# A change to a kernel

A Trainium2 kernel in raw Bass. Each change is traced through the code before it is run; then its result is given, and at the end why.

## The inputs

From the reference program:

~~~python
kernel_name = 'mk_dlrm_tower_d1_rec_r8_b570c2'
~~~

The reference program's inputs, by name, type and shape:

~~~text
dense_ctx: float32 [1024, 16]
ids: int32 [1024, 40]
tbl_0: float32 [125000, 16]
tbl_1: float32 [125000, 16]
tbl_2: float32 [1000, 16]
tbl_3: float32 [125000, 16]
tbl_4: float32 [1250, 16]
tbl_5: float32 [125000, 16]
tbl_6: float32 [125000, 16]
tbl_7: float32 [12500, 16]
tbl_8: float32 [1000, 16]
tbl_9: float32 [12500, 16]
tbl_10: float32 [12500, 16]
tbl_11: float32 [1000, 16]
tbl_12: float32 [125000, 16]
tbl_13: float32 [12500, 16]
tbl_14: float32 [125000, 16]
tbl_15: float32 [125000, 16]
tbl_16: float32 [125000, 16]
tbl_17: float32 [1250, 16]
tbl_18: float32 [1250, 16]
tbl_19: float32 [1000, 16]
tbl_20: float32 [125000, 16]
tbl_21: float32 [1250, 16]
tbl_22: float32 [1000, 16]
tbl_23: float32 [1250, 16]
tbl_24: float32 [1250, 16]
tbl_25: float32 [125000, 16]
tbl_26: float32 [12500, 16]
tbl_27: float32 [12500, 16]
tbl_28: float32 [1250, 16]
tbl_29: float32 [125000, 16]
tbl_30: float32 [125000, 16]
tbl_31: float32 [125000, 16]
tbl_32: float32 [1000, 16]
tbl_33: float32 [1250, 16]
tbl_34: float32 [12500, 16]
tbl_35: float32 [1000, 16]
tbl_36: float32 [1000, 16]
tbl_37: float32 [1000, 16]
tbl_38: float32 [1000, 16]
tbl_39: float32 [1000, 16]
W_top1: float32 [400, 512]
b_top1: float32 [512]
W_top2: float32 [512, 256]
b_top2: float32 [256]
W_top3: float32 [256, 1]
L0_rec_k0: float32 [128, 40, 40]
L0_rec_k1: float32 [128, 128, 40]
L0_rec_k2: float32 [128, 128, 40]
~~~

## The kernel

This version passes the check below. Parts that the changes do not touch are left out, as marked.

~~~python
from contextlib import ExitStack
import concourse.bass as bass
from concourse import mybir
F32 = mybir.dt.float32
F32R = mybir.dt.float32r
I32 = mybir.dt.int32
ALU = mybir.AluOpType
ACT = mybir.ActivationFunctionType
AX = mybir.AxisListType
P = 128
M, D = 40, 16
BATCH = 1024
QC = 512
QB = QC // D
QUADS = BATCH // QB
BB = P // D
JB = QC // P
BLOCKS = QUADS * JB
TB = P // BB
PARTIES = [*((first, 2 * TB) for first in range(0, BLOCKS - 2 * TB, 2 * TB)),
           (BLOCKS - 2 * TB, TB), (BLOCKS - TB, TB)]
ENDS = [first + size for first, size in PARTIES]
PARTY = max(size for first, size in PARTIES)
PARTY_OF_BLOCK = [i for i, (first, size) in enumerate(PARTIES) for k in range(size)]
MC = QC // P
CHUNKS = M // MC
M1 = M + 1
UNITS = [(0, 0, QC // 2), (0, QC // 2, QC // 2), *((n, 0, QC) for n in range(1, QUADS))]
UNIT_OF_BLOCK = [v for v, (n, at, cols) in enumerate(UNITS) for j in range(cols // P)]
UNIT_OF_QUAD = [1, *range(2, QUADS + 1)]
PACK = P // QB
EACH = M // PACK
HALF_PACK, HALF_EACH = 2 * PACK, EACH // 2
TURNS = 3
GP = TURNS * M
GROUPS = (M // 2 + 1) // TURNS
FIRST = GROUPS
ROWS = M + M // 2
HALF_ROWS = M + M // 2 + M // 10
PAIRS = ((0, 2), (2, 4), (4, 6), (6, 7))
HALF_PARTS = (0, 2, 4, 7)
NA = [5] * BLOCKS
NA[2:10:2] = [4] * 4
NA[BLOCKS - 2:] = [6, 7]
ND = [CHUNKS - n for n in NA]
YA, YD = 2, 3
RING = 8
A_LIST = [(b, a) for b in range(BLOCKS) for a in range(NA[b])]
V_LIST = [(b, c) for b in range(BLOCKS) for c in range(ND[b])]
A_AT = {chunk: i for i, chunk in enumerate(A_LIST)}
V_AT = {chunk: i for i, chunk in enumerate(V_LIST)}
SUMS_BEFORE = [sum(max(n - 1, 0) for n in NA[:b]) for b in range(BLOCKS + 1)]
AHEAD = [CHUNKS - n for n in ND]
# ... lines 54 to 56 left out
LATE_SUMS = 5
def slots():
    out, at = [], 0
    for b in range(BLOCKS):
        ahead = A_LIST[at:at + AHEAD[b]]
        at += len(ahead)
        size = max(ND[b] + len(ahead), CHUNKS)
        row, v = [], 0
        for u in range(size):
            if v < -(-(u + 1) * ND[b] // size):
                row.append(("V", b, v))
                v += 1
            elif ahead:
                row.append(("A", *ahead.pop(0)))
            else:
                row.append(None)
        assert v == ND[b] and not ahead
        out.append(row)
    assert at == len(A_LIST)
    return out
SLOTS = slots()
_times = [b + a / NA[b] for b, a in A_LIST] + [BLOCKS]
GATHERS_AT = [min((QUADS - 2) * EACH, 3 + int(_t * EACH / JB) + min(int(_t / 2), EACH - 3)) for _t in _times]
FRONT = {"first": (-24,), "pair": (-20, -13, -6, 2), "layer1": (1, 3, 5, 7, 8, 10, 11), "scalars": (17,),
         "ec": (17,), "x1_high": (12,), "x1_low": (13,), "z1": (14,)}
FRONT_OF_2 = {"first": (1,), "pair": (3, 6, 9, 11), "layer1": (9, 11, 13, 15, 17, 19, 20), "scalars": (4,),
              "ec": (5,), "x1_high": (21,), "x1_low": (22,), "z1": (23,)}
FRONT_OF_3 = {"first": (-8,), "pair": (-6, -2, 2, 6), "layer1": (1, 3, 5, 7, 8, 10, 11), "scalars": (-3,),
              "ec": (-3,), "x1_high": (12,), "x1_low": (13,), "z1": (14,)}
FRONT_OF_4 = {**FRONT, "first": (-17,), "pair": (-15, -11, -6, 2)}
FRONT_OF_HALF = {"first": ((0, 5),), "pair": ((0, 6), (0, 7), (0, 8), (0, 9)),
                 "layer1": ((0, 9), (0, 10), (0, 10), (0, 11), (0, 11), (1, 0), (1, 0)), "scalars": ((0, 8),),
                 "ec": ((0, 9),), "x1_high": ((1, 1),), "x1_low": ((1, 2),), "z1": ((1, 3),)}
FRONT_OF_1 = {"first": ((1, 8),), "pair": ((1, 9), (2, 0), (2, 1), (2, 3)),
              "layer1": ((2, 2), (2, 3), (2, 4), (2, 6), (2, 7), (2, 9), (2, 9)), "scalars": ((2, 0),),
              "ec": ((2, 1),), "x1_high": ((2, 10),), "x1_low": ((3, 0),), "z1": ((3, 2),)}
FRONTS = {2: FRONT_OF_2, 3: FRONT_OF_3, 4: FRONT_OF_4}
GB = 2
GRAMS = BLOCKS // GB
HALF = P // 2
HB = BB // 2
TURNED_AT = GB * HB * M1
MERGE_AT, MERGE_LATE_AT = 1, 4
GRAM_PLACES = [(GB * n + 3, 7) for n in range(GRAMS - 1)]
GRAM_PLACES[0:2] = (4, 6), (6, 9)
GRAM_AT = {at: n for n, at in enumerate(GRAM_PLACES)}
L3_FROM, L3_PARTS = 29, 14
Z_AFTER = L3_FROM + L3_PARTS
def chunks_after(b, u):
    ended = sum(end <= b for end in ENDS[:-1])
    return ended - 1, (b - ENDS[ended - 1] + 1) * CHUNKS + u if ended else -1
def place(name, i, v):
    if v <= 2:
        return (FRONT_OF_HALF, FRONT_OF_1)[v - 1][name][i]
    n = v - 1
    return divmod((n - 1) * JB * CHUNKS + FRONTS.get(n, FRONT)[name][i], CHUNKS)
STEPS_AT = {}
for _name in FRONT:
    for _v in range(1, len(UNITS)):
        for _i in range(len(FRONT[_name])):
            STEPS_AT.setdefault(place(_name, _i, _v), []).append((_name, _i, _v))
def grams_before(at):
    return sum(gram < at for gram in GRAM_PLACES)
def front_steps(b, u):
    return STEPS_AT.get((b, u), ())
def cin_tower(nc, e_rows, e_half, dense_t, ids, base, table, w1, b1, w2, b2, w3, k0_first, k0_second, k1_t, k2_t, out):
    B = BATCH
    H1, H2 = w1.shape[1], w2.shape[1]
    F1, F2 = H1 // P, H2 // P
    DC = dense_t.shape[0]
    with ExitStack() as ctx:
        def sb(name, shape, dt=F32):
            return ctx.enter_context(nc.sbuf_tensor(name, shape, dt))
        def shared(name, shape):
            with nc.sbuf_tensor(name, shape, F32) as tensor:
                pass
            return tensor, sb(name + "_late", shape, F32R)
        def sem(name):
            return ctx.enter_context(nc.semaphore(name))
# ... lines 136 to 140 left out
        rotated = [rotated_even, rotated_odd]
# ... lines 142 to 144 left out
        ec = [sb(f"ec{i}", [P, JB, M]) for i in range(4)]
# ... lines 146 to 154 left out
        x2 = [sb(f"x2{i}", [P, P]) for i in range(2 * GB)]
        mask = sb("mask", [P, BB])
        ebd = [sb(f"ebd{i}", [P, JB, BB, M1]) for i in range(2)]
        G_all, G_late = shared("G", [P, M1 * PARTY * BB])
        k1_raw = G_all[:, 0:M * P]
        def G_of(i):
            size = PARTIES[i][1] * BB
            return G_all[:, 0:M1 * size].rearrange("p (m b) -> p m b", b=size)
# ... lines 163 to 169 left out
        CONTEXT_ROWS = [slice(32 * k, 32 * k + DC) for k in range(3)]
# ... lines 171 to 175 left out
        def pieces(buffer, first, count):
            return [buffer[:, k * QC:(k + 1) * QC] for k in range(first, first + count)]
        w1z_hi, w1z_lo = pieces(G_half, 3, 3), pieces(late_low[:].rearrange("p g c -> p (g c)"), 0, 3)
        relu = [*pieces(rotated_odd[:].rearrange("p g c -> p (g c)"), 6, 2),
                *pieces(G_all[:, M1 * TB * BB:2 * M1 * TB * BB], 9, 1)]
        context_split = G_half[:, 6 * QC:9 * QC]
        w1d_split, dense_split = context_split[:, 0:H1], context_split[:, H1:H1 + B]
        w2_hi, w2_lo = k1h[:, 0:F1 * H2], k1h[:, 2 * QC:2 * QC + F1 * H2]
        w3_hi, w3_lo = k1h[:, 4 * QC:4 * QC + F2], k1h[:, 4 * QC + F2:4 * QC + 2 * F2]
        z_hi = [pieces(G_half, 0, 3), pieces(k1h, 5, 3)]
        z_lo = [[z_low[i][:, half * QC:(half + 1) * QC] for i in range(3)] for half in range(2)]
        h_hi = {(half, 0): pieces(k1l, 1, F1) for half in range(2)}
        h_lo = {(half, 0): [*pieces(k1l, 1 + F1 + F2, 3), x1h[0][:]] for half in range(2)}
        h_hi[0, 1], h_lo[0, 1] = pieces(k1l, 1 + F1, F2), [x1l[0][:], x1h[1][:]]
        h_hi[1, 1], h_lo[1, 1] = pieces(k2_late, 0, F2), pieces(k2_late, F2, F2)
        hidden = (F1, F2, 1)
        JOBS = [(half, layer, f) for half, layer in ((0, 0), (0, 1), (1, 0), (1, 1), (0, 2), (1, 2))
                for f in range(hidden[layer])]
        PARTS = [job for job in JOBS if job[1] < 2]
        JOBS_FIRST, JOBS_NEXT = F1 - 1, F1
        y = partial[0:1, 0, :, :].rearrange("p k o -> p (k o)")
        def bank(name):
            return ctx.enter_context(nc.psum_tensor(name, [P, QC], F32))
        y_act = [bank(f"y_act{i}") for i in range(YA)]
        y_dve = [bank(f"y_dve{i}") for i in range(YD)]
        x1_ps, g_ps, f_ps = bank("x1_ps"), bank("g_ps"), bank("f_ps")
        k1_banks = [*y_act, *y_dve]
        mlp_banks = [f_ps, *y_act, *y_dve]
        ids_in, k0_in, k2_in, late_in = sem("ids_in"), sem("k0_in"), sem("k2_in"), sem("late_in")
        ids_first_in, w1_in = sem("ids_first_in"), sem("w1_in")
        k1_in = [sem(f"k1_in{part}") for part in range(CHUNKS // 2)]
        gathered = [sem(f"gathered{i}") for i in range(4)]
        stored = [sem(f"stored{i}") for i in range(3)]
        first_in = [sem(f"first_in{i}") for i in range(3)]
        groups_in = [sem(f"groups_in{i}") for i in range(2)]
        half_in = [sem(f"half_in{i}") for i in range(len(HALF_PARTS) - 1)]
        placed = [sem(f"placed{i}") for i in range(2)]
        out_done = sem("out_done")
        pool_const, ids_ready, sum_step = sem("pool_const"), sem("ids_ready"), sem("sum_step")
        context_cleared = sem("context_cleared")
        scalars_turned, l1_step, ya_ready, yd_ready = (
            sem("scalars_turned"), sem("l1_step"), sem("ya_ready"), sem("yd_ready"))
        g_done, z3_done, mlp_done = sem("g_done"), sem("z3_done"), sem("mlp_done")
        k1h_ready, k1_copied, first_copied, ec_ready, x1h_ready = (
            sem("k1h_ready"), sem("k1_copied"), sem("first_copied"), sem("ec_ready"), sem("x1h_ready"))
        scaled_ready, g_out, z_out, mlp_out, split_high = (
            sem("scaled_ready"), sem("g_out"), sem("z_out"), sem("mlp_out"), sem("split_high"))
        z2_out = sem("z2_out")
        k0_ready, k1l_ready, ebd_cleared, pair_ready = (
            sem("k0_ready"), sem("k1l_ready"), sem("ebd_cleared"), sem("pair_ready"))
        x1l_ready, z1_out, acc_step, x2_ready = sem("x1l_ready"), sem("z1_out"), sem("acc_step"), sem("x2_ready")
        split_low, h_high, h_low = sem("split_low"), sem("h_high"), sem("h_low")
        STORES, LOADS = 2, TURNS
        def lane(v, lanes):
            return lanes if v == 0 else UNITS[v][0] % lanes
        def gathered_count(v):
            n = UNITS[v][0]
            if v == 0:
                return 16 * HALF_EACH
            return 16 * (HALF_EACH if n % 3 == 0 else EACH) + 16 * EACH * (n // 3)
        def stored_count(v):
            return 16 * STORES * (1 if v == 0 else UNITS[v][0] // 2 + 1)
        def loaded_count(v):
            return 16 * LOADS * (1 if v == 0 else UNITS[v][0] // 2 + 1)
        def placed_count(n):
            return 16 * BB * (n // 2 + 1)
        def sums_count(b):
            return SUMS_BEFORE[b + 1]
        def used_count(i):
            b, a = A_LIST[i]
            return SUMS_BEFORE[b] + max(a, 1)
        def seeded_count(b):
            return MC * (V_AT[b, 0] + 1)
        def block_count(b):
            return MC * (V_AT[b, ND[b] - 1] + 1)
        LATE = 10 * 16
        K1_PARTS = CHUNKS // 2
        def e_rows_of(v):
            n, at, cols = UNITS[v]
            if v < 2:
                return e_half[v * HALF_ROWS:(v + 1) * HALF_ROWS, :]
            return e_rows[n * ROWS:(n + 1) * ROWS, :]
        def load_rows(engine, v, first_group, end_group, landed):
            n, at, cols = UNITS[v]
            for a in range(TURNS):
                dst = rotated[n % 2][a * M:(a + 1) * M, first_group:end_group, at:at + cols]
                rows = e_rows_of(v)
                row = 0 if first_group == FIRST else TURNS * first_group + a
                rows = rows[row:row + M, :]
                (down, _), (across, _) = rows.ap
                src = bass.AP(tensor=rows.tensor, offset=rows.offset,
                              ap=[[down, M], [TURNS * down, end_group - first_group], [across, cols]])
                engine.dma_start(dst, src).then_inc(landed, 16)
        block = ctx.enter_context(nc.Block())
        @block.sync
        def _(sp):
# ... lines 272 to 285 left out
            def load(v):
                n, at, cols = UNITS[v]
                sp.wait_ge(stored[lane(v, 2)], stored_count(v))
                if n >= 2:
                    sp.wait_ge(l1_step, GROUPS * (UNIT_OF_QUAD[n - 2] + 1))
                if v == 0:
                    for first, end, landed in zip(HALF_PARTS, HALF_PARTS[1:], half_in):
                        load_rows(sp, v, first, end, landed)
                else:
                    load_rows(sp, v, FIRST, FIRST + 1, first_in[lane(v, 2)])
                    load_rows(sp, v, 0, GROUPS, groups_in[lane(v, 2)])
            def place_diagonal(n):
                sp.wait_ge(ec_ready, UNIT_OF_QUAD[n] + 1)
                if n >= 2:
                    sp.wait_ge(g_done, JB // GB * (n - 1))
                for b in range(BB):
                    rows = slice(b * D, (b + 1) * D)
                    sp.dma_start(ebd[n % 2][rows, :, b, 0:M], ec[n % 4][rows, :, :]).then_inc(placed[n % 2], 16)
            ids_of = ids.rearrange("p (n g) -> p n g", g=EACH)
            sp.dma_start(ids_all[:, 0:1, :], ids_of[:, 0:1, :]).then_inc(ids_first_in, 16)
# ... lines 306 to 322 left out
            for n in range(QUADS):
# ... lines 324 to 326 left out
                if n == QUADS - 2:
                    sp.wait_ge(l1_step, GROUPS * (len(UNITS) - 1))
                    sp.dma_start(w1z, w1[0:3 * P, :].rearrange("(k p) n -> p k n", p=P)).then_inc(w1_in, 16)
                    sp.dma_start(w2s, w2.rearrange("(k p) n -> p k n", p=P)).then_inc(late_in, 16)
                    sp.wait_ge(context_cleared, 1)
                    for rows in CONTEXT_ROWS:
                        sp.dma_start(w1d[rows, :], w1[3 * P:3 * P + DC, :]).then_inc(late_in, 16)
                        sp.dma_start(dense[rows, :], dense_t).then_inc(late_in, 16)
                if n + 1 < QUADS:
                    place_diagonal(n + 1)
                if n == 1:
# ... lines 338 to 340 left out
                    sp.dma_start(b2s[:], b2).then_inc(late_in, 16)
            sp.wait_ge(mlp_out, len(JOBS))
            sp.dma_start(out, y).then_inc(out_done, 16)
            sp.wait_ge(out_done, 16)
        SPLITS = [*((z[i][:, 0:QC], z_hi[0][i], z_lo[0][i]) for i in range(3)),
# ... lines 346 to 349 left out
        HIGHS_AT = {(BLOCKS - 20, 2): 0, (BLOCKS - 16, 2): 1, (BLOCKS - 12, 2): 2, (BLOCKS - 8, 2): 3, (BLOCKS - 8, 6): 4,
                    (BLOCKS - 6, 0): 5, (BLOCKS - 6, 4): 6, (BLOCKS - 5, 2): 7}
        LOWS_AT = {(BLOCKS - 20, 5): 0, (BLOCKS - 16, 5): 1, (BLOCKS - 12, 5): 2, (BLOCKS - 8, 5): 3, (BLOCKS - 8, 9): 4,
                   (BLOCKS - 6, 3): 5, (BLOCKS - 6, 8): 6, (BLOCKS - 5, 6): 7}
        @block.gpsimd
        def _(pool):
            def gather(n, g):
                if n >= 3 and g == 0:
                    pool.wait_ge(stored[(n - 3) % 2], stored_count(UNIT_OF_QUAD[n - 3]))
                pool.indirect_dma_start(e[n % 3][:, g * D:(g + 1) * D], None, table,
                                        bass.IndirectOffsetOnAxis(ap=ids_all[:, n, g:g + 1], axis=0))\
                    .then_inc(gathered[3 if n == 0 and g < HALF_EACH else n % 3], 16)
            nc.gpsimd.memset(mask[:], 1.0).then_inc(pool_const, 1)
            nc.gpsimd.memset(ident[:], 0.0).then_inc(pool_const, 1)
            pool.wait_ge(pool_const, 2)
            nc.gpsimd.affine_select(out=ident[:], in_=ident[:], compare_op=ALU.not_equal, fill=1.0, base=0,
                                    pattern=[[-1, P]], channel_multiplier=1).then_inc(pool_const, 1)
            nc.gpsimd.affine_select(out=mask[:], in_=mask[:], compare_op=ALU.is_ge, fill=0.0, base=0,
                                    pattern=[[-D, BB]], channel_multiplier=1).then_inc(pool_const, 1)
            pool.wait_ge(pool_const, 4)
            nc.gpsimd.affine_select(out=mask[:], in_=mask[:], compare_op=ALU.is_ge, fill=0.0, base=D - 1,
                                    pattern=[[D, BB]], channel_multiplier=-1).then_inc(pool_const, 1)
            pool.wait_ge(ids_first_in, 32)
            nc.gpsimd.tensor_tensor(ids_all[:, 0, :], ids_all[:, 0, :], base_sb[:, 0, :], ALU.add).then_inc(ids_ready, 1)
            pool.wait_ge(ids_ready, 1)
            for g in range(EACH):
                gather(0, g)
            pool.wait_ge(ids_in, 16)
            nc.gpsimd.tensor_tensor(ids_all[:, 1:QUADS, :], ids_all[:, 1:QUADS, :], base_sb[:, 1:2, :]
                                    .to_broadcast([P, QUADS - 1, EACH]), ALU.add).then_inc(ids_ready, 1)
            pool.wait_ge(ids_ready, 2)
            for g in range(EACH):
                gather(1, g)
            def add_chunk(i):
                b, a = A_LIST[i]
                pool.wait_ge(scaled_ready, i + 1)
                into = sums[:, b % 2, :]
                if a == 1:
                    if b >= 2 + LATE_SUMS:
                        pool.wait_ge(acc_step, seeded_count(b - 2))
                    elif b >= 2:
                        pool.wait_ge(x2_ready, b - 1)
                    first = scaled[:, (i - 1) % RING, :]
                else:
                    pool.wait_ge(sum_step, SUMS_BEFORE[b] + a - 1)
                    first = into
                nc.gpsimd.tensor_tensor(into, first, scaled[:, i % RING, :], ALU.add).then_inc(sum_step, 1)
            for i, (b, a) in enumerate(A_LIST):
                for q in range(GATHERS_AT[i - 1] if i else 0, GATHERS_AT[i]):
                    gather(2 + q // EACH, q % EACH)
                if (b, a) == (BLOCKS - 2 * JB, 0):
                    pool.wait_ge(l1_step, GROUPS * (len(UNITS) - 1))
                    pool.wait_ge(scalars_turned, len(UNITS) - 1)
                    nc.gpsimd.memset(context, 0.0).then_inc(context_cleared, 1)
                if a > 0:
                    add_chunk(i)
        @block.tensor
        def _(pe):
            def wait_g_ps(scalars_before, grams_before, parties_before):
                pe.wait_ge(ec_ready, scalars_before)
                if grams_before:
                    pe.wait_ge(g_out, grams_before)
                if parties_before:
                    pe.wait_ge(z_out, parties_before)
            def scalars(v):
                n, at, cols = UNITS[v]
                pe.wait_ge(first_in[lane(v, 2)], loaded_count(v))
                if v:
                    grams = grams_before(place("scalars", 0, v))
                    wait_g_ps(v, grams, sum(end < GB * grams for end in ENDS))
                for j in range(at // P, (at + cols) // P):
                    ins = nc.tensor.transpose(g_ps[:, TURNED_AT + j * M:TURNED_AT + (j + 1) * M], rotated[n % 2][0:M, FIRST, j * P:(j + 1) * P],
                                              ident[0:M, 0:M])
                ins.then_inc(scalars_turned, 1)
            def layer1(v, g):
                n, at, cols = UNITS[v]
                pe.wait_ge(pair_ready, len(PAIRS) * v + g // 2 + 1)
                if g == 0 and v:
                    pe.wait_ge(z1_out, v)
                    grams = grams_before(place("layer1", 0, v))
                    if grams:
                        pe.wait_ge(g_out, grams)
                nc.tensor.matmul(x1_ps[:, at:at + cols], k0s[:, g, :], rotated[n % 2][0:GP, g, at:at + cols],
                                 start=(g == 0), stop=(g == GROUPS - 1)).then_inc(l1_step, 1)
            def layer2(kind, b, c, met=set()):
                n, j, v = b // JB, b % JB, UNIT_OF_BLOCK[b]
                hi, lo = x1h[n % 2][:, j * P:(j + 1) * P], x1l[n % 2][:, j * P:(j + 1) * P]
                if v not in met:
                    met.add(v)
                    pe.wait_ge(x1h_ready, v + 1)
                    pe.wait_ge(x1l_ready, v + 1)
                if kind == "A":
                    i, u = A_AT[b, c], c
                    if i >= YA:
                        pe.wait_ge(scaled_ready, i - YA + 1)
                    dst, ready = y_act[i % YA], ya_ready
                else:
                    i, u = V_AT[b, c], NA[b] + c
                    if i >= YD:
                        pe.wait_ge(acc_step, MC * (i - YD + 1))
                    dst, ready = y_dve[i % YD], yd_ready
                cols = slice(u * QC, (u + 1) * QC)
                nc.tensor.matmul(dst[:], hi, k1h[:, cols], start=True, stop=False)
                nc.tensor.matmul(dst[:], hi, k1l[:, cols], start=False, stop=False)
                nc.tensor.matmul(dst[:], lo, k1h[:, cols], start=False, stop=True).then_inc(ready, 1)
            def gram(n):
                last = GB * n + GB - 1
                pe.wait_ge(x2_ready, last + 1)
                pe.wait_ge(placed[last // JB % 2], placed_count(last // JB))
                at = GRAM_PLACES[n] if n < len(GRAM_PLACES) else (BLOCKS, 0)
                wait_g_ps(1 + sum(at > place("scalars", 0, v) for v in range(1, len(UNITS))), n, PARTY_OF_BLOCK[GB * n])
                units = 1 + sum(at > place("layer1", GROUPS - 1, v) for v in range(1, len(UNITS)))
                assert units == 1 + sum(at > place("layer1", 0, v) for v in range(1, len(UNITS)))
                pe.wait_ge(z1_out, units)
                for i in range(GB):
                    b = GB * n + i
                    for half, bank in enumerate((g_ps, x1_ps)):
                        rows, samples = slice(half * HALF, (half + 1) * HALF), slice(half * HB, (half + 1) * HB)
                        ins = nc.tensor.matmul(bank[:, i * HB * M1:(i + 1) * HB * M1], x2[b % (2 * GB)][rows, :],
                                               ebd[b // JB % 2][rows, b % JB, samples, :].rearrange("p b m -> p (b m)"),
                                               start=True, stop=True)
                ins.then_inc(g_done, 1)
            def layer3(i, first_field, end_field):
                samples = PARTIES[i][1] * BB
                if first_field == 0:
                    pe.wait_ge(g_out, ENDS[i] // GB)
                    at = GRAM_PLACES[ENDS[i] // GB - 1] if ENDS[i] < BLOCKS else (BLOCKS, 0)
                    pe.wait_ge(ec_ready, 1 + sum(at >= place("scalars", 0, v) for v in range(1, len(UNITS))))
                    if i == 0:
                        pe.wait_ge(k2_in, 16)
                for m in range(first_field, end_field):
                    ins = nc.tensor.matmul(g_ps[:, 0:samples], k2[:, m * P:(m + 1) * P], G_of(i)[:, m, :],
                                           start=(m == 0), stop=(m == M - 1))
                if end_field == M:
                    ins.then_inc(z3_done, 1)
            pe.wait_ge(pool_const, 5)
            scalars(0)
            pe.wait_ge(k0_ready, 1)
            for g in range(GROUPS):
                layer1(0, g)
            pe.wait_ge(k1l_ready, CHUNKS)
            for b in range(BLOCKS):
                for u, chunk in enumerate(SLOTS[b]):
                    if chunk is not None:
                        layer2(*chunk)
                    for name, i, v in front_steps(b, u):
                        if name == "scalars":
                            scalars(v)
                    if (b, u) in GRAM_AT:
                        gram(GRAM_AT[b, u])
                    party, passed = chunks_after(b, u)
                    if L3_FROM <= passed < L3_FROM + L3_PARTS:
                        layer3(party, *(M * (passed - L3_FROM + k) // L3_PARTS for k in range(2)))
                    for name, i, v in front_steps(b, u):
                        if name == "layer1":
                            layer1(v, i)
            def dense_layer(done):
                half, layer, f = JOBS[done]
                bank = done % len(mlp_banks)
                if done >= len(mlp_banks):
                    pe.wait_ge(mlp_out, done - len(mlp_banks) + 1)
                elif 1 <= bank <= YA:
                    pe.wait_ge(scaled_ready, len(A_LIST))
                elif bank > YA:
                    pe.wait_ge(acc_step, MC * len(V_LIST))
                ps = mlp_banks[bank][0:P if layer < 2 else 1, :]
                if layer == 0:
                    factors = [(w1z_hi[i][:, f * P:(f + 1) * P], w1z_lo[i][:, f * P:(f + 1) * P],
                                z_hi[half][i], z_lo[half][i]) for i in range(3)]
                    pe.wait_ge(split_low, SPLIT_CONTEXT)
                    nc.tensor.matmul(ps, w1d_split[:, f * P:(f + 1) * P], dense_split[:, half * QC:(half + 1) * QC],
                                     start=True, stop=False)
                else:
                    wh, wl, size = (w2_hi, w2_lo, H2) if layer == 1 else (w3_hi, w3_lo, 1)
                    width = min(P, size)
                    factors = [(wh[:, i * size + f * width:i * size + (f + 1) * width],
                                wl[:, i * size + f * width:i * size + (f + 1) * width],
                                h_hi[half, layer - 1][i], h_lo[half, layer - 1][i]) for i in range(hidden[layer - 1])]
                    pe.wait_ge(split_low, SPLIT_W2 if layer == 1 else SPLIT_W3)
                for i, (wh_i, wl_i, in_hi, in_lo) in enumerate(factors):
                    if layer == 0 and half == 1:
                        pe.wait_ge(split_low, SPLIT_Z + i)
                    if layer and f == 0:
                        pe.wait_ge(h_low, PARTS.index((half, layer - 1, i)) + 1)
                    nc.tensor.matmul(ps, wh_i, in_hi, start=(layer > 0 and i == 0), stop=False)
                    nc.tensor.matmul(ps, wl_i, in_hi, start=False, stop=False)
                    ins = nc.tensor.matmul(ps, wh_i, in_lo, start=False, stop=(i == len(factors) - 1))
                ins.then_inc(mlp_done, 1)
            for done in range(JOBS_FIRST):
                dense_layer(done)
            gram(GRAMS - 1)
            for done in range(JOBS_FIRST, JOBS_NEXT):
                dense_layer(done)
            layer3(len(PARTIES) - 1, 0, M)
            for done in range(JOBS_NEXT, len(JOBS)):
                dense_layer(done)
        @block.scalar
        def _(act):
            def copy_first(v):
                n, at, cols = UNITS[v]
                act.wait_ge(first_in[lane(v, 2)], loaded_count(v))
                if v:
                    act.wait_ge(pair_ready, len(PAIRS) * v)
                nc.scalar.copy(f_ps[0:GP, 0:cols], rotated[n % 2][0:GP, FIRST, at:at + cols]).then_inc(first_copied, 1)
            def take_scalars(v):
                n, at, cols = UNITS[v]
                act.wait_ge(scalars_turned, v + 1)
                if v and place("scalars", 0, v) in GRAM_AT:
                    act.wait_ge(g_done, GRAM_AT[place("scalars", 0, v)] + 1)
                if n >= 4:
                    act.wait_ge(acc_step, block_count(JB * (n - 3) - 1))
                    act.wait_ge(placed[n % 2], placed_count(n - 4))
                first, end = at // P, (at + cols) // P
                nc.scalar.copy(ec[n % 4][:, first:end, :], g_ps[:, TURNED_AT + first * M:TURNED_AT + end * M]
                               .rearrange("p (j m) -> p j m", m=M))\
                    .then_inc(ec_ready, 1)
            def take_x1(v):
                n, at, cols = UNITS[v]
                act.wait_ge(l1_step, GROUPS * (v + 1))
                nc.scalar.copy(x1h[n % 2][:, at:at + cols], x1_ps[:, at:at + cols]).then_inc(x1h_ready, 1)
            def scale_chunk(b, a):
                i, n, j = A_AT[b, a], b // JB, b % JB
                act.wait_ge(ya_ready, i + 1)
                if a == 0:
                    act.wait_ge(ec_ready, UNIT_OF_BLOCK[b] + 1)
                if i >= RING:
                    act.wait_ge(sum_step, used_count(i - RING))
                for k in range(MC):
                    m = a * MC + k
                    ins = nc.scalar.activation(scaled[:, i % RING, k * P:(k + 1) * P], y_act[i % YA][:, k * P:(k + 1) * P],
                                               ACT.Copy, scale=ec[n % 4][:, j, m:m + 1])
                ins.then_inc(scaled_ready, 1)
            def take_gram(n):
                act.wait_ge(g_done, n + 1)
                i = PARTY_OF_BLOCK[GB * n]
                first = (GB * n - PARTIES[i][0]) * BB
                if first == 0 and n:
                    act.wait_ge(z3_done, i)
                into = G_of(i)[:, :, first:first + GB * BB].rearrange("p m (i h b) -> p h i b m", i=GB, h=2)
                for half, bank in enumerate((g_ps, x1_ps)):
                    ins = nc.scalar.copy(into[:, half], bank[:, 0:GB * HB * M1].rearrange("p (i b m) -> p i b m", i=GB, m=M1))
                ins.then_inc(g_out, 1)
            def take_z2(i):
                first, size = PARTIES[i]
                samples = slice(first * BB, (first + size) * BB)
                act.wait_ge(g_out, ENDS[i] // GB)
                nc.scalar.copy(z[1][:, samples], G_of(i)[:, M, :]).then_inc(z2_out, 1)
            def take_z(i):
                first, size = PARTIES[i]
                samples = slice(first * BB, (first + size) * BB)
                act.wait_ge(z3_done, i + 1)
                nc.scalar.copy(z[2][:, samples], g_ps[:, 0:size * BB]).then_inc(z_out, 1)
            def split(n):
                if n == 0:
                    act.wait_ge(z_out, 2)
                    act.wait_ge(z1_out, UNIT_OF_QUAD[QC // QB - 1] + 1)
                if n == 3:
                    act.wait_ge(w1_in, 16)
                if n == 6:
                    act.wait_ge(late_in, LATE)
                if n == 10:
                    act.wait_ge(z1_out, len(UNITS))
                source, hi, lo = SPLITS[n]
                nc.scalar.copy(hi, source).then_inc(split_high, 1)
            for part in range(CHUNKS):
                cols = slice(part * QC, (part + 1) * QC)
                act.wait_ge(k1_in[part * K1_PARTS // CHUNKS], 16)
                nc.scalar.copy(k1h[:, cols], k1_raw[:, cols]).then_inc(k1h_ready, 1)
                if part >= len(k1_banks):
                    act.wait_ge(k1l_ready, part - len(k1_banks) + 1)
                nc.scalar.copy(k1_banks[part % len(k1_banks)][:], k1_raw[:, cols]).then_inc(k1_copied, 1)
                if part == CHUNKS - 1:
                    act.wait_ge(stored[lane(0, 2)], stored_count(0))
                    load_rows(act, 0, FIRST, FIRST + 1, first_in[lane(0, 2)])
            copy_first(0)
            take_scalars(0)
            take_x1(0)
            for b in range(BLOCKS):
                for u, chunk in enumerate(SLOTS[b]):
                    if chunk is not None and chunk[0] == "A":
                        scale_chunk(*chunk[1:])
                    if (b, u) in GRAM_AT:
                        take_gram(GRAM_AT[b, u])
                    party, passed = chunks_after(b, u)
                    if passed == Z_AFTER:
                        take_z2(party)
                        take_z(party)
                    for name, i, v in front_steps(b, u):
                        if name == "first":
                            copy_first(v)
                        elif name == "ec":
                            take_scalars(v)
                        elif name == "x1_high":
                            take_x1(v)
                    if (b, u) in HIGHS_AT:
                        split(HIGHS_AT[b, u])
            def take_layer(done):
                half, layer, f = JOBS[done]
                act.wait_ge(mlp_done, done + 1)
                ps = mlp_banks[done % len(mlp_banks)]
                if layer == 2:
                    nc.scalar.copy(y[:, half * QC:(half + 1) * QC], ps[0:1, :]).then_inc(mlp_out, 1)
                    return
                part = PARTS.index((half, layer, f))
                if part >= len(relu):
                    act.wait_ge(h_low, part - len(relu) + 1)
                bias = (b1s, b2s)[layer][:, f:f + 1]
                nc.scalar.activation(relu[part % len(relu)], ps[:], ACT.Relu, bias=bias).then_inc(mlp_out, 1)
            for done in range(JOBS_FIRST):
                take_layer(done)
                split(8 + done)
            take_gram(GRAMS - 1)
            take_z2(len(PARTIES) - 1)
            for done in range(JOBS_FIRST, JOBS_NEXT):
                take_layer(done)
            act.wait_ge(z2_out, len(PARTIES))
            split(11)
            take_z(len(PARTIES) - 1)
            act.wait_ge(z_out, len(PARTIES))
            split(12)
            for done in range(JOBS_NEXT, len(JOBS)):
                take_layer(done)
        @block.vector
        def _(dve):
            def pair(v, i):
                n, at, cols = UNITS[v]
                first, end = PAIRS[i]
                if i == 0:
                    dve.wait_ge(first_copied, v + 1)
# ... lines 679 to 684 left out
                own = f_ps[0:GP, 0:cols].rearrange("p (a c) -> p a c", a=1).to_broadcast([GP, end - first, cols])
                nc.vector.tensor_tensor(rows, own, rows, ALU.mult).then_inc(pair_ready, 1)
            def take_x1(v):
                n, at, cols = UNITS[v]
                dve.wait_ge(x1h_ready, v + 1)
                nc.vector.tensor_tensor(x1l[n % 2][:, at:at + cols], x1_ps[:, at:at + cols],
                                        x1h[n % 2][:, at:at + cols].bitcast(F32), ALU.subtract).then_inc(x1l_ready, 1)
            def take_z1(v):
                n, at, cols = UNITS[v]
                nc.vector.tensor_reduce(z[0][:, (n * QC + at) // D:(n * QC + at + cols) // D],
                                        x1_ps[:, at:at + cols].rearrange("p (b d) -> p b d", d=D),
                                        AX.X, ALU.add).then_inc(z1_out, 1)
            def sum_chunk(b, c):
                i, n, j = V_AT[b, c], b // JB, b % JB
                dve.wait_ge(yd_ready, i + 1)
                if c == 0:
                    dve.wait_ge(ec_ready, UNIT_OF_BLOCK[b] + 1)
                    if b >= LATE_SUMS:
                        dve.wait_ge(sum_step, sums_count(b))
# ... lines 704 to 718 left out
            def merge(b):
                dve.wait_ge(acc_step, block_count(b))
                if b >= 2 * GB:
                    dve.wait_ge(g_done, (b - 2 * GB) // GB + 1)
                if b < LATE_SUMS:
                    dve.wait_ge(sum_step, sums_count(b))
                terms = partial[:, b % 2, 0:2 * MC if b < LATE_SUMS else MC, :]
                nc.vector.tensor_reduce(x2[b % (2 * GB)][:], terms.rearrange("p k o -> p o k"), AX.X, ALU.add)\
                    .then_inc(x2_ready, 1)
            def split(n):
                source, hi, lo = SPLITS[n]
                dve.wait_ge(split_high, n + 1)
                if lo is None:
                    rows = CONTEXT_ROWS[1 if hi is w1d_split else 2]
                    source, hi = source[rows, :], hi[rows, :]
                    lo = hi
                nc.vector.tensor_tensor(lo, source, hi.bitcast(F32), ALU.subtract).then_inc(split_low, 1)
# ... lines 736 to 771 left out
            def take_layer(part):
                half, layer, f = PARTS[part]
                dve.wait_ge(mlp_out, JOBS.index((half, layer, f)) + 1)
                full, hi = relu[part % len(relu)], h_hi[half, layer][f]
                if half and layer == 0:
                    dve.wait_ge(mlp_done, JOBS.index((0, 1, F2 - 1)) + 1)
                elif half and f == 0:
                    dve.wait_ge(z3_done, len(PARTIES))
                nc.vector.tensor_copy(hi, full).then_inc(h_high, 1)
                dve.wait_ge(h_high, part + 1)
                nc.vector.tensor_tensor(h_lo[half, layer][f], full, hi.bitcast(F32), ALU.subtract).then_inc(h_low, 1)
            for part in range(JOBS_FIRST):
                take_layer(part)
# ... lines 785 to 791 left out
def kernel(**inputs):
# ... lines 793 to 810 left out
    first, second = [], []
# ... lines 812 to 828 left out
    ap = {k: nc.dram_tensor("in_" + k, v.shape, mybir.dt.from_np(v.dtype), kind="ExternalInput").ap()
          for k, v in arrays.items()}
    B = a["ids"].shape[0]
    out = nc.dram_tensor("out_y", (1, B), F32, kind="ExternalOutput").ap()
    e_rows = nc.dram_tensor("e_rows", (QUADS * ROWS, QC), F32, kind="Internal").ap()
    e_half = nc.dram_tensor("e_half", (2 * HALF_ROWS, QC // 2), F32, kind="Internal").ap()
# ... lines 835 to 839 left out
~~~

## The check

Each version is built for the chip and then run in the instruction-level simulator with its race detector on. The run must end, and the outputs must be finite and agree with the reference within bounds. A version can fail by a data race, a semaphore race, a deadlock, NaN or inf, wrong values, a read of memory that it has not written, or a refusal by the build. The simulator fills memory that was never written with NaN and refuses most reads of bytes that still belong to an earlier tile. The race detector takes semaphore waits and drains, with what follows from them, as order. Queue order serves between TensorE's matmuls and transposes, except in the row-tile case below; on another engine it does not order a compute instruction's write after an earlier compute instruction's read, whatever the distance. It also counts as data races, when nothing orders them, two engines on one PSUM bank and 32-partition quadrant, reads included; two matmuls from different row tiles of one tiling mode into one bank and quadrant; and two Pool instructions in which different Q7 cores both read or both write the same 16 partitions, the cores being counted from each operand's start partition. A wait on an engine's compute instruction covers its earlier compute instructions. Most reads of SBUF or PSUM bytes last written under another tensor's name are refused, padding included.

## Change 1, to the kernel above

~~~diff
--- before.py
+++ after.py
@@ -77,7 +77,7 @@
 SLOTS = slots()
 _times = [b + a / NA[b] for b, a in A_LIST] + [BLOCKS]
 GATHERS_AT = [min((QUADS - 2) * EACH, 3 + int(_t * EACH / JB) + min(int(_t / 2), EACH - 3)) for _t in _times]
-FRONT = {"first": (-24,), "pair": (-20, -13, -6, 2), "layer1": (1, 3, 5, 7, 8, 10, 11), "scalars": (17,),
+FRONT = {"first": (-19,), "pair": (-15, -9, -3, 2), "layer1": (1, 3, 5, 7, 8, 10, 11), "scalars": (17,),
          "ec": (17,), "x1_high": (12,), "x1_low": (13,), "z1": (14,)}
 FRONT_OF_2 = {"first": (1,), "pair": (3, 6, 9, 11), "layer1": (9, 11, 13, 15, 17, 19, 20), "scalars": (4,),
               "ec": (5,), "x1_high": (21,), "x1_low": (22,), "z1": (23,)}
@@ -91,16 +91,21 @@
               "layer1": ((2, 2), (2, 3), (2, 4), (2, 6), (2, 7), (2, 9), (2, 9)), "scalars": ((2, 0),),
               "ec": ((2, 1),), "x1_high": ((2, 10),), "x1_low": ((3, 0),), "z1": ((3, 2),)}
 FRONTS = {2: FRONT_OF_2, 3: FRONT_OF_3, 4: FRONT_OF_4}
-GB = 2
+GB = JB
 GRAMS = BLOCKS // GB
 HALF = P // 2
 HB = BB // 2
-TURNED_AT = GB * HB * M1
+GRAM_STEPS = [(0, 3, "f", 0), (1, 0, "x1", 0), (0, 0, "g", 0), (1, 1, "x1", 1), (0, 1, "g", 1), (1, 2, "x1", 2),
+              (0, 2, "g", 2), (1, 3, "f", 1)]
+TURNED_AT = 2 * HB * M1
+TURNED_IN_G = 4
 MERGE_AT, MERGE_LATE_AT = 1, 4
-GRAM_PLACES = [(GB * n + 3, 7) for n in range(GRAMS - 1)]
-GRAM_PLACES[0:2] = (4, 6), (6, 9)
+GRAM_PLACES = [(GB * (n + 1) + 1, 7) for n in range(GRAMS - 1)]
+GRAM_PLACES[0] = (GB + 2, 9)
 GRAM_AT = {at: n for n, at in enumerate(GRAM_PLACES)}
-L3_FROM, L3_PARTS = 29, 14
+GRAM_TAKEN_AT = {divmod(b * CHUNKS + u + later, CHUNKS): (n, part)
+                 for n, (b, u) in enumerate(GRAM_PLACES) for part, later in enumerate((0, 5, 10) if n else (0, 2, 4))}
+L3_FROM, L3_PARTS = 40, 14
 Z_AFTER = L3_FROM + L3_PARTS
 def chunks_after(b, u):
     ended = sum(end <= b for end in ENDS[:-1])
@@ -200,6 +205,10 @@
         y_dve = [bank(f"y_dve{i}") for i in range(YD)]
         x1_ps, g_ps, f_ps = bank("x1_ps"), bank("g_ps"), bank("f_ps")
         k1_banks = [*y_act, *y_dve]
+        gram_banks = {"g": g_ps, "x1": x1_ps, "f": f_ps}
+        def turned_of(v):
+            bank = g_ps if UNITS[v][0] < TURNED_IN_G else f_ps
+            return bank[:, TURNED_AT:TURNED_AT + JB * M]
         mlp_banks = [f_ps, *y_act, *y_dve]
         ids_in, k0_in, k2_in, late_in = sem("ids_in"), sem("k0_in"), sem("k2_in"), sem("late_in")
         ids_first_in, w1_in = sem("ids_first_in"), sem("w1_in")
@@ -216,10 +225,12 @@
         scalars_turned, l1_step, ya_ready, yd_ready = (
             sem("scalars_turned"), sem("l1_step"), sem("ya_ready"), sem("yd_ready"))
         g_done, z3_done, mlp_done = sem("g_done"), sem("z3_done"), sem("mlp_done")
+        f_lower_done = sem("f_lower_done")
         k1h_ready, k1_copied, first_copied, ec_ready, x1h_ready = (
             sem("k1h_ready"), sem("k1_copied"), sem("first_copied"), sem("ec_ready"), sem("x1h_ready"))
         scaled_ready, g_out, z_out, mlp_out, split_high = (
             sem("scaled_ready"), sem("g_out"), sem("z_out"), sem("mlp_out"), sem("split_high"))
+        f_out = sem("f_out")
         z2_out = sem("z2_out")
         k0_ready, k1l_ready, ebd_cleared, pair_ready = (
             sem("k0_ready"), sem("k1l_ready"), sem("ebd_cleared"), sem("pair_ready"))
@@ -405,20 +416,20 @@
                     add_chunk(i)
         @block.tensor
         def _(pe):
-            def wait_g_ps(scalars_before, grams_before, parties_before):
-                pe.wait_ge(ec_ready, scalars_before)
-                if grams_before:
-                    pe.wait_ge(g_out, grams_before)
-                if parties_before:
-                    pe.wait_ge(z_out, parties_before)
+            def wait_turned(v, at):
+                pe.wait_ge(ec_ready, v)
+                grams = grams_before(at)
+                if grams:
+                    pe.wait_ge(g_out, grams)
+                if UNITS[v][0] >= TURNED_IN_G:
+                    pe.wait_ge(pair_ready, len(PAIRS) * (v + 1))
             def scalars(v):
                 n, at, cols = UNITS[v]
                 pe.wait_ge(first_in[lane(v, 2)], loaded_count(v))
                 if v:
-                    grams = grams_before(place("scalars", 0, v))
-                    wait_g_ps(v, grams, sum(end < GB * grams for end in ENDS))
+                    wait_turned(v, place("scalars", 0, v))
                 for j in range(at // P, (at + cols) // P):
-                    ins = nc.tensor.transpose(g_ps[:, TURNED_AT + j * M:TURNED_AT + (j + 1) * M], rotated[n % 2][0:M, FIRST, j * P:(j + 1) * P],
+                    ins = nc.tensor.transpose(turned_of(v)[:, j * M:(j + 1) * M], rotated[n % 2][0:M, FIRST, j * P:(j + 1) * P],
                                               ident[0:M, 0:M])
                 ins.then_inc(scalars_turned, 1)
             def layer1(v, g):
@@ -457,24 +468,33 @@
                 pe.wait_ge(x2_ready, last + 1)
                 pe.wait_ge(placed[last // JB % 2], placed_count(last // JB))
                 at = GRAM_PLACES[n] if n < len(GRAM_PLACES) else (BLOCKS, 0)
-                wait_g_ps(1 + sum(at > place("scalars", 0, v) for v in range(1, len(UNITS))), n, PARTY_OF_BLOCK[GB * n])
+                pe.wait_ge(ec_ready, 1 + sum(at > place("scalars", 0, v) for v in range(1, len(UNITS))
+                                             if UNITS[v][0] < TURNED_IN_G))
+                if n:
+                    pe.wait_ge(g_out, n)
+                if PARTY_OF_BLOCK[GB * n]:
+                    pe.wait_ge(z_out, PARTY_OF_BLOCK[GB * n])
                 units = 1 + sum(at > place("layer1", GROUPS - 1, v) for v in range(1, len(UNITS)))
                 assert units == 1 + sum(at > place("layer1", 0, v) for v in range(1, len(UNITS)))
                 pe.wait_ge(z1_out, units)
-                for i in range(GB):
-                    b = GB * n + i
-                    for half, bank in enumerate((g_ps, x1_ps)):
-                        rows, samples = slice(half * HALF, (half + 1) * HALF), slice(half * HB, (half + 1) * HB)
-                        ins = nc.tensor.matmul(bank[:, i * HB * M1:(i + 1) * HB * M1], x2[b % (2 * GB)][rows, :],
-                                               ebd[b // JB % 2][rows, b % JB, samples, :].rearrange("p b m -> p (b m)"),
-                                               start=True, stop=True)
+                units = 1 + sum(at > place("pair", len(PAIRS) - 1, v) for v in range(1, len(UNITS)))
+                assert units == 1 + sum(at > place("first", 0, v) for v in range(1, len(UNITS)))
+                pe.wait_ge(pair_ready, len(PAIRS) * units)
+                for half, j, name, k in GRAM_STEPS:
+                    b = GB * n + j
+                    if (name, half) == ("f", 1):
+                        pe.wait_ge(f_lower_done, n + 1)
+                    rows, samples = slice(half * HALF, (half + 1) * HALF), slice(half * HB, (half + 1) * HB)
+                    ins = nc.tensor.matmul(gram_banks[name][:, k * HB * M1:(k + 1) * HB * M1], x2[b % (2 * GB)][rows, :],
+                                           ebd[b // JB % 2][rows, b % JB, samples, :].rearrange("p b m -> p (b m)"),
+                                           start=True, stop=True)
+                    if (name, half) == ("f", 0):
+                        ins.then_inc(f_lower_done, 1)
                 ins.then_inc(g_done, 1)
             def layer3(i, first_field, end_field):
                 samples = PARTIES[i][1] * BB
                 if first_field == 0:
                     pe.wait_ge(g_out, ENDS[i] // GB)
-                    at = GRAM_PLACES[ENDS[i] // GB - 1] if ENDS[i] < BLOCKS else (BLOCKS, 0)
-                    pe.wait_ge(ec_ready, 1 + sum(at >= place("scalars", 0, v) for v in range(1, len(UNITS))))
                     if i == 0:
                         pe.wait_ge(k2_in, 16)
                 for m in range(first_field, end_field):
@@ -550,6 +570,11 @@
                 act.wait_ge(first_in[lane(v, 2)], loaded_count(v))
                 if v:
                     act.wait_ge(pair_ready, len(PAIRS) * v)
+                    here = place("first", 0, v)
+                    taken = sum(at < here for at, (gram, part) in GRAM_TAKEN_AT.items() if part == 0)
+                    if taken:
+                        act.wait_ge(f_out, taken)
+                    act.wait_ge(ec_ready, 1 + sum(place("ec", 0, w) < here for w in range(1, len(UNITS))))
                 nc.scalar.copy(f_ps[0:GP, 0:cols], rotated[n % 2][0:GP, FIRST, at:at + cols]).then_inc(first_copied, 1)
             def take_scalars(v):
                 n, at, cols = UNITS[v]
@@ -560,7 +585,7 @@
                     act.wait_ge(acc_step, block_count(JB * (n - 3) - 1))
                     act.wait_ge(placed[n % 2], placed_count(n - 4))
                 first, end = at // P, (at + cols) // P
-                nc.scalar.copy(ec[n % 4][:, first:end, :], g_ps[:, TURNED_AT + first * M:TURNED_AT + end * M]
+                nc.scalar.copy(ec[n % 4][:, first:end, :], turned_of(v)[:, first * M:end * M]
                                .rearrange("p (j m) -> p j m", m=M))\
                     .then_inc(ec_ready, 1)
             def take_x1(v):
@@ -579,16 +604,22 @@
                     ins = nc.scalar.activation(scaled[:, i % RING, k * P:(k + 1) * P], y_act[i % YA][:, k * P:(k + 1) * P],
                                                ACT.Copy, scale=ec[n % 4][:, j, m:m + 1])
                 ins.then_inc(scaled_ready, 1)
-            def take_gram(n):
+            def take_gram(n, part):
                 act.wait_ge(g_done, n + 1)
                 i = PARTY_OF_BLOCK[GB * n]
                 first = (GB * n - PARTIES[i][0]) * BB
-                if first == 0 and n:
+                if first == 0 and n and part == 0:
                     act.wait_ge(z3_done, i)
                 into = G_of(i)[:, :, first:first + GB * BB].rearrange("p m (i h b) -> p h i b m", i=GB, h=2)
-                for half, bank in enumerate((g_ps, x1_ps)):
-                    ins = nc.scalar.copy(into[:, half], bank[:, 0:GB * HB * M1].rearrange("p (i b m) -> p i b m", i=GB, m=M1))
-                ins.then_inc(g_out, 1)
+                if part == 0:
+                    nc.scalar.copy(into[:, :, GB - 1], f_ps[:, 0:2 * HB * M1].rearrange("p (h b m) -> p h b m", h=2, m=M1))\
+                        .then_inc(f_out, 1)
+                    return
+                half, bank = ((1, x1_ps), (0, g_ps))[part - 1]
+                ins = nc.scalar.copy(into[:, half, 0:GB - 1], bank[:, 0:(GB - 1) * HB * M1]
+                                     .rearrange("p (i b m) -> p i b m", i=GB - 1, m=M1))
+                if part == 2:
+                    ins.then_inc(g_out, 1)
             def take_z2(i):
                 first, size = PARTIES[i]
                 samples = slice(first * BB, (first + size) * BB)
@@ -628,8 +659,8 @@
                 for u, chunk in enumerate(SLOTS[b]):
                     if chunk is not None and chunk[0] == "A":
                         scale_chunk(*chunk[1:])
-                    if (b, u) in GRAM_AT:
-                        take_gram(GRAM_AT[b, u])
+                    if (b, u) in GRAM_TAKEN_AT:
+                        take_gram(*GRAM_TAKEN_AT[b, u])
                     party, passed = chunks_after(b, u)
                     if passed == Z_AFTER:
                         take_z2(party)
@@ -658,7 +689,8 @@
             for done in range(JOBS_FIRST):
                 take_layer(done)
                 split(8 + done)
-            take_gram(GRAMS - 1)
+            for part in range(3):
+                take_gram(GRAMS - 1, part)
             take_z2(len(PARTIES) - 1)
             for done in range(JOBS_FIRST, JOBS_NEXT):
                 take_layer(done)
~~~

### Trace

1. Hunks, in diff order.
   - FRONT "first" and "pair" slots move for f_ps.
   - GB goes from 2 to 4, so GRAMS = 32 and x2 has 8 buffers. GRAM_STEPS spreads a gram over g_ps, x1_ps and f_ps. TURNED_AT = 2*164 = 328. GRAM_PLACES, GRAM_TAKEN_AT and L3_FROM change.
   - gram_banks and turned_of are new: units with n < 4 turn in g_ps, later ones in f_ps.
   - Semaphores f_lower_done and f_out are new.
   - PE: wait_turned replaces wait_g_ps, gram is rewritten, and layer3 loses its ec_ready wait.
   - ACT: copy_first gains f_out and ec_ready waits, take_scalars reads turned_of, take_gram has three parts, and the tail calls all three.
   - Untouched: `mlp_banks = [f_ps, *y_act, *y_dve]`, dense_layer, and ACT take_layer.

2. Sizes. HB*M1 = 4*41 = 164. The g and x1 banks use 3*164 = 492 columns, f_ps uses 328, and the turned scalars use 328..487. All are at most 512. x2 grows by 4 tensors of 512 bytes per partition, 2 KiB; the total cannot be formed from the printed lines. The copies in take_gram have four dims on both sides: `into[:, :, GB - 1]` is p,h,b,m against f_ps p,h,b,m, and `into[:, half, 0:GB - 1]` is p,i,b,m. Step k = half in f_ps matches h, and k = j in g and x1 matches i.

3. Gram feeding. Gram 0 is at (6,9) with x2_ready >= 4. Gram 1 is at (9,7) with x2_ready >= 8. Gram 30 is at (125,7), and gram 31 comes after the loop. Each covers exactly one quad, so `placed_count(last // JB)` is that quad's count. place_diagonal(n) waits g_done >= n-1, which covers gram n-2, the last user of ebd[n % 2]. merge(b) for b >= 8 waits g_done (b-8)//4+1, which covers x2[b % 8].

4. Do row tiles collide in f_ps? The (f,0) matmul uses rows 0:64 and (f,1) uses rows 64:128. Before the second, `pe.wait_ge(f_lower_done, n + 1)` waits on the first, which increments once per gram. Transposes from rows 0:40 into f_ps precede (f,0), so that wait covers them too. g_ps takes only half 0 and x1_ps only half 1. This closes.

5. Middle trip, general n: copy_first at (4n-6,1), last pair at (4n-4,2), scalars, ec and gram n-2 at (4n-3,7). The previous gram n-3 is at (4n-7,7), and its f part is copied in that slot on ACT, before copy_first. scalars waits pair_ready 4(v+1), so DVE has left f_ps. take_scalars waits g_done of the coinciding gram, because that place is in GRAM_AT, so its read does not meet the gram's write. The gram writes f_ps columns 0:328 and spares 328:488. The next copy_first is at (4n-2,1), later on ACT, and waits ec_ready.

6. First trips. For n = 3, scalars at (7,7) goes to g_ps and waits g_out >= 1; gram 0 is taken at (6,9), (7,1), (7,3). copy_first for n = 3 is at (7,2), after f_out 1. Gram 1 at (9,7) waits ec_ready for all units with n < 4, which protects columns 328..491 of g_ps. The asserts hold for gram 0: for n = 2 the last pair is (5,1) and the last layer1 is (6,0), both before (6,9); for n = 3 the first is at (7,2).

7. x1_ps and g_ps afterwards. Layer1 of unit n+1 at (4n,1) waits g_out for gram n-2, whose part 2 is at (4n-2,7). Layer3 of a party runs from (end+3,0) to (end+4,3), after the party's last g_out at (end+2,7). take_z is at (end+4,4), and the next gram at (end+5,7) waits z_out. The removed ec_ready wait in layer3 protected g_ps scalars; with n >= 4 those are now in f_ps, so it is not needed at ends 32 and later.

8. Tail on PE. H1 gives F1 = 4 (three pieces plus one in h_lo), so JOBS_FIRST = 3. PE runs dense_layer(0), (1), (2), then gram(31). Job 0 has bank = 0, so `ps = mlp_banks[0]` is f_ps over all partitions and 512 columns. Job 0 increments mlp_done. ACT take_layer(0) waits mlp_done >= 1 and reads f_ps in the Relu activation, incrementing mlp_out to 1.

9. What orders the first matmul of gram(31)? It is `(0, 3, "f", 0)`, a write to f_ps columns 0..163. Waits in front of it:
   - ec_ready for n < 4 units: long past.
   - g_out >= 31: ACT part 2 of gram 30 at (126,7), before take_layer(0) on ACT.
   - z_out >= 4: take_z(3) at (116,4), also earlier.
   - z1_out and pair_ready: all units, finished before the tail.
   - placed: the DMA of quad 31, earlier.
   - x2_ready >= 128: merge(127) on DVE.

   dense_layer(1) and (2) wait scaled_ready for all A chunks and split_low, with no mlp_out. `pe.wait_ge(mlp_out, done - len(mlp_banks) + 1)` starts at done = 6.

10. Could x2_ready close it? Only if DVE issued merge(127) after its own take_layer(0), which waits mlp_out >= 1. The printed merge waits acc_step, g_done and, for b < 5, sum_step, with no mlp_out. The call site lies in omitted lines. The printed DVE take_layer loop follows the block containing the main loop, and nothing printed ties merge to mlp_out.

11. Consequence. ACT reads f_ps for job 0 while PE may write it. In the passing code gram wrote only g_ps and x1_ps, neither of which is in mlp_banks, so no wait was needed. The Trainium skill's PSUM page says that a TensorE write and a ScalarE read of one bank and quadrant at once is a collision and must be semaphore-guarded. If the overwrite lands first, hidden values of job 0 in columns 0..327 are also wrong.

12. The reverse direction. ACT take_gram(31, 0) follows take_layer(0..2) in program order, and job 6, the next writer of f_ps, follows layer3's g_out >= 32. That side closes. For dense_layer(0) itself, gram 30's f copy is at (125,7), and PE's late layer2 waits on scaled_ready should cover it, though the omitted AHEAD lines prevent an exact count.

13. Weighing. The body of the pipeline holds together. The tail leaves gram(31) writing f_ps with no printed order against ACT's read of job 0, and the detector needs only the missing order. Wrong values would come second. The remaining doubt is the omitted place of merge(127). The forecast is a data race on f_ps.

Verdict before the run: it fails with a data race (chance of passing: 10 in 100).

### Result

The version failed with a data race.

~~~text
PsumBankConflict: PSUM bank conflict (core 0): PE WRITE(f_ps) and the earlier Activation READ(f_ps) both use PSUM bank 7, partitions 0-31, and nothing orders them: the earlier instruction is Activation instruction #2788 and engine PE is only synchronized with Activation instructions through #2787.
Prior Instruction I-14749 : ACT Activation wait:S[mlp_done]>=1 out=[dt.float32@rotated1_set+3072:[[4096, 128], [1, 512]]] in=[dt.float32@f_ps_set:[[512, 128], [1, 512]], dt.float32@b1s_set:[[4, 128], [1, 1]], 1, 0] func=ActivationFunctionType.Relu  update:S[mlp_out]++1
Current Instruction I-9954 :  PE Matmult wait:S[pair_ready]>=132 out=[dt.float32@f_ps_set:[[512, 128], [1, 164]]] in=[dt.float32@ebd1_set+984:[[1312, 64], [1, 164]], dt.float32@x27_set:[[128, 64], [1, 128]]] start_tensor_calc=True stop_tensor_calc=True tile_size=(64, 128) tile_position=(0, 0)  update:S[f_lower_done]++1
~~~

## Trying a fix

Steps 8 to 11 found this fault. Activation #2788, which waits mlp_done>=1, is take_layer(0). PE I-9954, columns 0..163 of f_ps, is the first step of gram(GRAMS - 1). PE knows ACT only through #2787, so the gram must wait for mlp_out >= 1.

~~~diff
--- before.py
+++ after.py
@@ -558,4 +558,5 @@
             for done in range(JOBS_FIRST):
                 dense_layer(done)
+            pe.wait_ge(mlp_out, 1)
             gram(GRAMS - 1)
             for done in range(JOBS_FIRST, JOBS_NEXT):
~~~

The first mlp_out increment comes from the Relu that reads f_ps for job 0, so the wait orders that read before the gram. It cannot deadlock: take_layer(0) needs only mlp_done >= 1, raised before the gram. Later increments follow on ACT in order. Job 6 rewrites f_ps after g_out >= 32. No space is added. The remaining risk is a later fault in the tail or wrong values hidden by the stop. Chance of passing: 88 in 100.

The patched version passed the check.

The run confirms that `pe.wait_ge(mlp_out, 1)` closes the missing order and hides no second fault from the check; the patched version was not run on a chip. The patch cures the fault. It gives up only the overlap of the last gram with job 0's Relu. The gram starts on `f_ps`, so its later matmuls queue behind that wait as well. The check reported no other place that needs such a wait.

## Why change 1 failed

The deciding rule, in the message and on the Trainium skill's PSUM page, is that a TensorE write and a ScalarE read of one bank and quadrant need a guard. Before the change the gram wrote only `g_ps` and `x1_ps`, neither of them in `mlp_banks`, which protected the job there. On a chip, overlap raises `PSUM_COLLISION` and can corrupt the read, and an earlier overwrite gives wrong hidden values. How often that happens was not measured.

The trace in hindsight. Steps 8 to 11 decided it and hold: they name the exact pair of accesses. Step 10 left open whether `x2_ready` carried an order through the omitted call site of `merge`; the message settles that it did not. Step 12's cover for `dense_layer(0)` against gram 30's `f_ps` copy rested on the partly omitted schedule ("should cover it"); the patched version keeps those lines and passed, so the checker found that order sufficient. Step 8's F1 = 4 was inferred from the `h_lo` lists.

To carry over. When a change moves a matmul's output into a PSUM bank that another phase also uses, check every place where the phases interleave, the tail included, for an order, direct or through other waits, between the new write and each read or write that another engine makes in the same quadrant of that bank.
